# A change to a kernel

A Trainium2 kernel in Tile for eight cores. Each change is traced through the code before it is run; then its result is given, and at the end why.

## The inputs

From the reference program:

~~~python
kernel_name = 'mk_flamingo_gated_d1_seqx_r4_44239e'
~~~

The reference program's inputs, by name, type and shape, before any split over the cores:

~~~text
x: bfloat16 [16, 128, 256]
ctx_1024: bfloat16 [16, 128, 256]
g_xattn: bfloat16 [1]
g_ffn: bfloat16 [1]
L0_ffn_router_w: bfloat16 [256, 8]
L0_ffn_w1: bfloat16 [8, 256, 1024]
L0_ffn_b1: bfloat16 [8, 1024]
L0_ffn_w2: bfloat16 [8, 1024, 256]
L0_ffn_b2: bfloat16 [8, 256]
~~~

## The kernel

This version passes the check below.

~~~python
import numpy as np
import ml_dtypes
import concourse.bass as bass
import concourse.tile as tile
from concourse import libnrt, mybir
BF = mybir.dt.bfloat16
F32 = mybir.dt.float32
U32 = mybir.dt.uint32
I32 = mybir.dt.int32
ACTF = mybir.ActivationFunctionType
ALU = mybir.AluOpType
P = 128
D = 256
S = 128
NB = 2
E = 8
H = 1024
HC = 8
C = 64
BIG = 256.0
EPS = 1e-5
CORES = ("core_a", "core_b", "hbm")
def input_shard_spec():
    return {"x": (CORES, None, None), "ctx_1024": (CORES, None, None)}
def _tables():
    heads, hd = 16, 16
    half = hd // 2
    gam = 1.0 - np.exp(np.linspace(np.log(1.0 / 32.0), np.log(1.0 / 512.0), heads))
    base = (np.arange(0, hd, 2, dtype=np.float64) + 0.4 * hd) / (1.4 * hd)
    pos = np.arange(S, dtype=np.float64)
    scale = base[None, :] ** (pos / 512.0)[:, None]
    inv = 1.0 / 10000.0 ** (np.arange(half, dtype=np.float64) / half)
    ang = pos[:, None] * inv[None, :]
    sgn = np.tile(np.array([-1.0, 1.0]), half)
    dec = gam[None, :] ** (pos - 64.0)[:, None]
    out = []
    for down in (True, False):
        sc = 1.0 / scale if down else scale
        dc = 1.0 / dec if down else dec
        cos = np.repeat(np.cos(ang) * sc, 2, axis=-1)
        sin = np.repeat(np.sin(ang) * sc, 2, axis=-1) * sgn[None, :]
        out.append((dc[:, :, None] * cos[:, None, :]).reshape(S, D))
        out.append((dc[:, :, None] * sin[:, None, :]).reshape(S, D))
    return out
def _bf(a):
    return np.ascontiguousarray(a.astype(np.float32)).astype(ml_dtypes.bfloat16)
def _pack(cols):
    off, pos, parts = {}, 0, []
    for k, v in cols.items():
        off[k] = (pos, v.shape[1])
        parts.append(v)
        pos += v.shape[1]
        if pos % 2:
            parts.append(np.zeros((P, 1)))
            pos += 1
    return np.concatenate(parts, axis=1), off
def _consts():
    p = np.arange(P)
    ml = p % 64
    a = {}
    a["ident"] = np.eye(P)
    ev = ((p // 16) % 2 == 0).astype(np.float64)[:, None]
    a["even"] = np.concatenate([ev, 1.0 - ev], axis=1)
    a["causal"] = (ml[:, None] <= np.arange(64)[None, :]).astype(np.float64)
    a["bdiag"] = (p[:, None] // 16 == p[None, :] // 16).astype(np.float64)
    b = {}
    b["tri"] = (p[:, None] < p[None, :]).astype(np.float64) - BIG * np.eye(P)
    b["iota8"] = np.tile(np.arange(E, dtype=np.float64)[None, :], (P, 1))
    return _pack(a), _pack(b)
def kernel(tc, ins, outs):
    nc = tc.nc
    (ca, offa), (cb, offb) = _consts()
    tabs = _tables()
    tk_dram = nc.inline_tensor(_bf(np.concatenate(tabs[0:2], axis=1)), name="rope_k")
    ca = np.concatenate([ca] + tabs[2:4], axis=1)
    ca_dram = nc.inline_tensor(_bf(ca), name="const_a")
    cb_dram = nc.inline_tensor(_bf(cb), name="const_b")
    with tc.sbuf_pool(name="sb", bufs=1) as sb:
        fin = [sb.tile([P, D], BF, name=f"fin{b}") for b in range(NB)]
        every = [sb.tile([P, 8, D], BF, name=f"every{b}") for b in range(NB)]
        rx = [sb.tile([P, 8, 2 * C], BF, name=f"rx{b}") for b in range(NB)]
        yr = [sb.tile([P, 2, 8, C], BF, name=f"yr{b}") for b in range(NB)]
        crx = sb.tile([1, 8, NB], I32, name="crx")
        shared = [t[:] for t in (*every, *rx, *yr, crx)]
        with tc.collective(replica_groups=[list(range(8))], shared_outs=shared, sems=9) as cc:
            with tc.manual_schedule():
                _compute(tc, cc, sb, ins, fin, rx, yr, crx, offa, offb, ca, cb, tk_dram, ca_dram, cb_dram)
            _gather(tc, cc, outs[0], fin, every)
def _gather(tc, cc, out, fin, every):
    nc = tc.nc
    sems = cc.sems[5:9]
    ov = out.rearrange("(r b) s d -> b s r d", r=8)
    for arm in tc.SwitchCoreId([mybir.EngineType.Pool, mybir.EngineType.SP], n=256):
        me = arm.logical % 8
        phys = [libnrt.logical_to_physical_core_id(arm.logical - me + r, arm.node_id_4, trn_type="TRN2") for r in range(8)]
        assert phys[me] == arm.pa.phys
        mask = [libnrt.get_dma_mask_from_physical(p, phys[0]) for p in phys]
        full = max(bin(m).count("1") for m in mask)
        far = [int(bin(m).count("1") < full) for m in mask]
        if me == 0:
            for b in range(NB):
                nc.sync.dma_start(out=ov[b, :, 0, :], in_=fin[b][:])
            for b in range(NB):
                for f in (1, 0):
                    rs_ = [r for r in range(1, 8) if far[r] == f]
                    lo, hi = rs_[0], rs_[-1] + 1
                    assert rs_ == list(range(lo, hi))
                    cc.wait_inc(sems[2 * f + b], sum(bin(mask[r]).count("1") for r in rs_), acquire=[every[b][:, lo:hi, :]])
                    nc.sync.dma_start(out=ov[b, :, lo:hi, :], in_=every[b][:, lo:hi, :])
        else:
            pa = libnrt.PhysicalAddress.from_phys(phys[0], node_id=arm.node_id_4)
            for b in range(NB):
                cc.remote_dma(every[b][:, me, :], fin[b][:], remote_sem=sems[2 * far[me] + b], pid=pa.pnc, routing_id=pa.rid,
                              dma_engine_mask=mask[me])
def _compute(tc, cc, sb, ins, fin, rx, yr, crx, offa, offb, ca, cb, tk_dram, ca_dram, cb_dram):
    nc = tc.nc
    x, ctx = ins["x"], ins["ctx_1024"]
    xs = sb.tile([P, NB, D], BF, name="xs")
    nc.sync.dma_start(out=xs[:], in_=x.rearrange("b s d -> s b d"))
    tk = sb.tile([P, 2, D], BF, name="tk")
    nc.scalar.dma_start(out=tk[:], in_=tk_dram[:].rearrange("p (a d) -> p a d", a=2))
    gx = sb.tile([P, 2], BF, name="gx")
    cx = sb.tile([P, NB, D], BF, name="cx")
    nc.sync.dma_start(out=cx[:], in_=ctx.rearrange("b s d -> s b d"))
    nc.scalar.dma_start(out=gx[:, 0:1], in_=ins["g_xattn"].rearrange("(o n) -> o n", o=1).to_broadcast([P, 1]))
    cat = sb.tile([P, ca.shape[1]], BF, name="cat")
    tq = cat[:, ca.shape[1] - 2 * D:].rearrange("p (a d) -> p a d", a=2)
    nc.sync.dma_start(out=cat[:], in_=ca_dram[:])
    wr = sb.tile([P, 2, E], BF, name="wr")
    b1r = sb.tile([P, P], BF, name="b1r")
    cbt = sb.tile([P, cb.shape[1]], BF, name="cbt")
    nc.vector.memset(b1r[64:128, :], 0.0)
    nc.gpsimd.dma_start(out=wr[:], in_=ins["L0_ffn_router_w"].rearrange("(c p) e -> p c e", p=P))
    nc.gpsimd.dma_start(out=cbt[:], in_=cb_dram[:])
    nc.scalar.dma_start(out=gx[:, 1:2], in_=ins["g_ffn"].rearrange("(o n) -> o n", o=1).to_broadcast([P, 1]))
    nc.gpsimd.dma_start(out=b1r[0:64, :], in_=ins["L0_ffn_b1"].rearrange("e (c p) -> (e c) p", p=P))
    nc.gpsimd.dma_start(out=b1r[64:80, :], in_=ins["L0_ffn_b2"].rearrange("e (c p) -> (e c) p", p=P))
    mine_p = nc.gpsimd.partition_id()
    mine = nc.sync.partition_id()
    w1 = sb.tile([P, 2, H], BF, name="w1")
    w2 = sb.tile([P, HC, D], BF, name="w2")
    nc.sync.dma_start(out=w1[:], in_=ins["L0_ffn_w1"][bass.ds(mine, 1)].rearrange("o (c p) h -> p (o c) h", p=P))
    nc.sync.dma_start(out=w2[:], in_=ins["L0_ffn_w2"][bass.ds(mine, 1)].rearrange("o (c p) d -> p (o c) d", p=P))
    def cv(k):
        if k in offa:
            o, n = offa[k]
            return cat[:, o:o + n]
        o, n = offb[k]
        return cbt[:, o:o + n]
    nc.scalar.preload_act_table(ACTF.Gelu)
    ones = sb.tile([P, P], BF, name="ones")
    iotac = sb.tile([P, C], BF, name="iotac")
    dum = sb.tile([P, P], BF, name="dum")
    nc.vector.memset(dum[:], 0.0)
    mhalf = sb.tile([P, NB], F32, name="mhalf")
    nc.vector.memset(mhalf[:], -0.5)
    nc.vector.memset(ones[:], 1.0)
    hT = [sb.tile([P, HC, 8, C], BF, name=f"hT{b}") for b in range(NB)]
    yT = [sb.tile([P, 8, 2, C], BF, name=f"yT{b}") for b in range(NB)]
    def spin(bank, n, w=512):
        for _ in range(n):
            nc.tensor.matmul(bank[:, 0:w], lhsT=dum[:], rhs=dum[:, 0:1].to_broadcast([P, w]), start=True, stop=True, skip_group_check=True)
    tg = sb.tile([P, 2], F32, name="tg")
    nc.scalar.activation(tg[:, 0:1], gx[:, 0:1], ACTF.Tanh)
    bst = sb.tile([P, NB, 6], F32, name="bst")
    mv = sb.tile([P, NB, 2], F32, name="mv")
    rs = sb.tile([P, NB], F32, name="rs")
    ve = sb.tile([P, NB], F32, name="ve")
    rsg = sb.tile([P, NB], F32, name="rsg")
    for b in range(NB):
        nc.vector.bn_stats(bst[:, b, :], xs[:, b, :])
    for b in range(NB):
        nc.vector.bn_aggr(mv[:, b, :], bst[:, b, :])
    nc.vector.tensor_scalar(ve[:], mv[:, :, 1], EPS, None, ALU.add)
    nc.gpsimd.tensor_tensor(rs[:], ve[:], mhalf[:], ALU.pow)
    nc.gpsimd.tensor_tensor(rsg[:], rs[:], tg[:, 0:1].to_broadcast([P, NB]), ALU.mult)
    ev = sb.tile([P, 2], F32, name="ev")
    nc.gpsimd.tensor_copy(ev[:], cv("even"))
    nc.gpsimd.iota(iotac[:], pattern=[[1, C]], base=-int(BIG), channel_multiplier=0, allow_small_or_imprecise_dtypes=True)
    def pairs(ap):
        return ap.rearrange("p (i two) -> p i two", two=2)
    def rope(pr, src, tab, b):
        nc.vector.tensor_tensor(pr[b][:, 0, :], src, tab[:, 0, :], ALU.mult)
        nc.vector.tensor_tensor(pairs(pr[b][:, 1, :]), pairs(src)[:, :, ::-1], pairs(tab[:, 1, :]), ALU.mult)
    kp = [sb.tile([P, 2, D], BF, name=f"kp{b}") for b in range(NB)]
    qp = [sb.tile([P, 2, D], BF, name=f"qp{b}") for b in range(NB)]
    xc = [sb.tile([P, D], BF, name=f"xc{b}") for b in range(NB)]
    for b in range(NB):
        rope(kp, cx[:, b, :], tk, b)
    for b in range(NB):
        nc.vector.tensor_scalar(xc[b][:], xs[:, b, :], mv[:, b, 0:1], rsg[:, b:b + 1], ALU.subtract, ALU.mult)
    for b in range(NB):
        rope(qp, xc[b][:], tq, b)
    kT = sb.tile([P, 4, P], BF, name="kT")
    qT = [sb.tile([P, 2, 2, P], BF, name=f"qT{b}") for b in range(NB)]
    sm = [[sb.tile([P, 4, 64], BF, name=f"sm{b}{r}") for r in range(4)] for b in range(NB)]
    stt = sb.tile([P, 4, P], BF, name="stt")
    x1 = [sb.tile([P, D], BF, name=f"x1_{b}") for b in range(NB)]
    bst2 = sb.tile([P, NB, 6], F32, name="bst2")
    mv2 = sb.tile([P, NB, 2], F32, name="mv2")
    rs2 = sb.tile([P, NB], F32, name="rs2")
    ve2 = sb.tile([P, NB], F32, name="ve2")
    whl = sb.tile([P, 2, 2, E], BF, name="whl")
    with tc.psum_pool(name="psa", bufs=1) as psa:
        def bank(k, w=512):
            return psa.tile([P, w], F32, name=k, tag="s", bufs=4)
        o = [psa.tile([P, D], F32, name=f"o{b}", tag=f"o{b}") for b in range(NB)]
        def tp(k, shape, nm, dt=F32):
            return psa.tile(shape, dt, name=nm, tag=f"tp{k}")
        def turn(dst, pr, c):
            cs = slice(c * P, (c + 1) * P)
            nc.tensor.matmul(dst, lhsT=pr[:, 0, cs], rhs=cv("ident"), start=True, stop=False)
            nc.tensor.matmul(dst, lhsT=pr[:, 1, cs], rhs=cv("ident"), start=False, stop=True)
        spin(bank("wet"), 8)
        tpk = psa.tile([P, 4, P], F32, name="tpk", tag="s", bufs=4)
        for b in range(NB):
            for c in range(2):
                turn(tpk[:, 2 * b + c, :], kp[b], c)
        nc.scalar.copy(kT[:], tpk[:])
        st = psa.tile([P, 4, P], F32, name="st", tag="s", bufs=4)
        for b in range(NB):
            for c in range(2):
                cs = slice(c * P, (c + 1) * P)
                nc.tensor.matmul(st[:, 2 * b + c, :], lhsT=kp[b][0:64, 0, cs], rhs=cx[0:64, b, cs], start=True, stop=False)
                nc.tensor.matmul(st[:, 2 * b + c, :], lhsT=kp[b][0:64, 1, cs], rhs=cx[0:64, b, cs], start=False, stop=True)
        nc.vector.tensor_tensor(stt[:], st[:], cv("bdiag").unsqueeze(1).to_broadcast([P, 4, P]), ALU.mult)
        tpq = [tp(b, [P, 2, P], f"tpq{b}") for b in range(NB)]
        for b in range(NB):
            for c in range(2):
                turn(tpq[b][:, c, :], qp[b], c)
        for b in range(NB):
            nc.tensor.matmul(o[b][:], lhsT=cv("ident"), rhs=xs[:, b, :], start=True, stop=False, skip_group_check=True)
        wm = psa.tile([P, E], F32, name="wm", tag="s", bufs=4)
        for c in range(2):
            nc.tensor.matmul(wm[:], lhsT=ones, rhs=wr[:, c, :], start=(c == 0), stop=(c == 1))
        for par in range(2):
            nc.scalar.activation(qT[0][:, :, par, :], tpq[0][:], ACTF.Copy, scale=ev[:, par:par + 1])
        nc.vector.tensor_scalar(qT[1][:, :, 1, :], tpq[1][:], ev[:, 1:2], None, ALU.mult)
        nc.scalar.activation(qT[1][:, :, 0, :], tpq[1][:], ACTF.Copy, scale=ev[:, 0:1])
        for t in range(2):
            nc.gpsimd.memset(yT[t][:], 0.0)
        b1T = sb.tile([P, P], F32, name="b1T")
        wmm = sb.tile([P, E], F32, name="wmm")
        wcf = sb.tile([P, 2, E], F32, name="wcf")
        nc.scalar.activation(wmm[:], wm[:], ACTF.Copy, scale=1.0 / D)
        nc.scalar.activation(tg[:, 1:2], gx[:, 1:2], ACTF.Tanh)
        spin(bank("wet"), 4)
        sps = [[None] * 4 for _ in range(NB)]
        def score(b, r):
            if b == 1 and r < 2:
                sps[b][r] = tp(r, [P, 4, 64], f"sps{b}{r}")
            else:
                sps[b][r] = psa.tile([P, 4, 64], F32, name=f"sps{b}{r}", tag="s", bufs=4)
            for c in range(2):
                for blk in range(2):
                    nc.tensor.matmul(
                        sps[b][r][64 * blk:64 * blk + 64, 2 * c:2 * c + 2, :],
                        lhsT=kT[32 * r:32 * r + 32, 2 * b + c, 64 * blk:64 * blk + 64],
                        rhs=qT[b][32 * r:32 * r + 32, c, :, 64 * blk:64 * blk + 64],
                        start=True, stop=True)
        def past(b):
            for c in range(2):
                for par in range(2):
                    nc.tensor.matmul(o[b][64:128, c * P:(c + 1) * P], lhsT=qT[b][:, c, par, 64:128], rhs=stt[:, 2 * b + c, :],
                                     start=False, stop=False, skip_group_check=True)
        for r in range(4):
            score(0, r)
        for r in range(2):
            score(1, r)
        past(0)
        past(1)
        for r in range(2, 4):
            score(1, r)
        cau = cv("causal").unsqueeze(1).to_broadcast([P, 4, 64])
        for b, r in ((0, 1), (0, 2), (1, 0), (1, 1), (1, 2)):
            nc.scalar.copy(sm[b][r][:], sps[b][r][:])
        for b, r in ((0, 0), (0, 3)):
            nc.vector.tensor_tensor(sm[b][r][:], sps[b][r][:], cau, ALU.mult)
        nc.gpsimd.tensor_tensor(sm[0][1][:], sm[0][1][:], cau, ALU.mult)
        nc.vector.tensor_tensor(sm[0][2][:], sm[0][2][:], cau, ALU.mult)
        nc.vector.tensor_tensor(sm[1][0][:], sm[1][0][:], cau, ALU.mult)
        nc.vector.tensor_tensor(sm[1][3][:], sps[1][3][:], cau, ALU.mult)
        nc.gpsimd.tensor_tensor(sm[1][1][:, 0:2, :], sm[1][1][:, 0:2, :], cau[:, 0:2, :], ALU.mult)
        nc.vector.tensor_tensor(sm[1][2][:], sm[1][2][:], cau, ALU.mult)
        nc.vector.tensor_tensor(sm[1][1][:, 2:4, :], sm[1][1][:, 2:4, :], cau[:, 2:4, :], ALU.mult)
        def attend(b, rows):
            for r in rows:
                for c in range(2):
                    for par in range(2):
                        h = c * 8 + r * 2 + par
                        for blk in range(2):
                            nc.tensor.matmul(
                                o[b][64 * blk:64 * blk + 64, h * 16:h * 16 + 16],
                                lhsT=sm[b][r][64 * blk:64 * blk + 64, 2 * c + par, :],
                                rhs=cx[64 * blk:64 * blk + 64, b, h * 16:h * 16 + 16],
                                start=False, stop=True, skip_group_check=True)
        nc.gpsimd.tensor_tensor(wcf[:], wr[:], wmm[:].unsqueeze(1).to_broadcast([P, 2, E]), ALU.subtract)
        nc.gpsimd.tensor_copy(whl[:, 0, :, :], wcf[:])
        nc.gpsimd.tensor_tensor(whl[:, 1, :, :], wcf[:], whl[:, 0, :, :], ALU.subtract)
        attend(0, (0, 3, 2, 1))
        xtp, x1T = [None] * NB, [None] * NB
        nc.scalar.copy(x1[0][:], o[0][:])
        attend(1, (0, 3))
        nc.vector.bn_stats(bst2[:, 0, :], x1[0][:])
        def turn_x1(b):
            xtp[b] = tp(b, [P, 2, P], f"xtp{b}", BF)
            x1T[b] = sb.tile([P, 2, P], BF, name=f"x1T{b}")
            for c in range(2):
                nc.tensor.transpose(xtp[b][:, c, :], x1[b][:, c * P:(c + 1) * P], cv("ident"))
            nc.scalar.copy(x1T[b][:], xtp[b][:])
        attend(1, (2, 1))
        nc.scalar.copy(x1[1][:], o[1][:])
        spin(bank("wet"), 1)
        turn_x1(0)
        spin(bank("wet"), 1, 384)
        nc.vector.bn_aggr(mv2[:, 0, :], bst2[:, 0, :])
        nc.vector.bn_stats(bst2[:, 1, :], x1[1][:])
        turn_x1(1)
        b1p = psa.tile([P, P], BF, name="b1p", tag="s", bufs=4)
        nc.tensor.transpose(b1p[:], b1r[:], cv("ident"))
        nc.scalar.copy(b1T[:], b1p[:])
        bown = sb.tile([P, HC + 2], F32, name="bown")
        nc.gpsimd.tensor_copy(bown[:, 0:HC], b1T[:, bass.ds(mine_p * HC, HC)])
        nc.gpsimd.tensor_copy(bown[:, HC:HC + 2], b1T[:, bass.ds(mine_p * 2 + E * HC, 2)])
        spin(bank("wet"), 1)
        nc.vector.bn_aggr(mv2[:, 1, :], bst2[:, 1, :])
        nc.vector.tensor_scalar(ve2[:], mv2[:, :, 1], EPS, None, ALU.add)
        ngm = sb.tile([P, 1], F32, name="ngm")
        nc.gpsimd.tensor_scalar(ngm[:], mv2[:, 1, 0:1], -1.0, None, ALU.mult)
        nc.gpsimd.tensor_tensor(rs2[:], ve2[:], mhalf[:], ALU.pow)
        xn = [sb.tile([P, D], BF, name=f"xn{b}") for b in range(NB)]
        lg = [tp(0, [P, E], "lg0"), psa.tile([P, E], F32, name="lg1", tag="s", bufs=4)]
        for b in range(NB):
            k = 0
            for c in range(2):
                for hl in range(2):
                    nc.tensor.matmul(lg[b][:], lhsT=x1T[b][:, c, :], rhs=whl[:, hl, c, :], start=(k == 0), stop=(k == 3))
                    k += 1
        ops = [psa.tile([P, D], F32, name=f"ops{b}", tag=f"o{b}") for b in range(NB)]
        for b in range(NB):
            nc.tensor.matmul(ops[b][:], lhsT=cv("ident"), rhs=x1[b][:], start=True, stop=False, skip_group_check=True)
        spin(bank("wet"), 2)
        m8 = sb.tile([P, NB, 8], F32, name="m8")
        i8 = sb.tile([P, NB, 8], U32, name="i8")
        def top(b):
            nc.vector.max(m8[:, b, :], lg[b][:])
            nc.vector.max_index(i8[:, b, :], m8[:, b, :], lg[b][:])
        s12 = sb.tile([P, NB, 2, E], BF, name="s12")
        rk = [tp(1, [P, E], "rk0"), psa.tile([P, E], F32, name="rk1", tag="s", bufs=4)]
        for b in range(NB):
            top(b)
            nc.vector.tensor_tensor(s12[:, b], cv("iota8").unsqueeze(1).to_broadcast([P, 2, E]),
                                    i8[:, b, 0:2].unsqueeze(2).to_broadcast([P, 2, E]), ALU.is_equal)
            for k in range(2):
                nc.tensor.matmul(rk[b][:], lhsT=cv("tri"), rhs=s12[:, b, k, :], start=(k == 0), stop=(k == 1))
        ct = psa.tile([1, NB, E], F32, name="ct", tag="s", bufs=4)
        for k in range(2):
            nc.tensor.matmul(ct[:], lhsT=ones[:, 0:1], rhs=s12[:, :, k, :], start=(k == 0), stop=(k == 1))
        spin(bank("wet"), 2)
        nmr = sb.tile([P, 1], F32, name="nmr")
        nc.gpsimd.tensor_tensor(nmr[:], ngm[:], rs2[:, 1:2], ALU.mult)
        nc.vector.tensor_scalar(xn[0][:], x1[0][:], mv2[:, 0, 0:1], rs2[:, 0:1], ALU.subtract, ALU.mult)
        nc.scalar.activation(xn[1][:], x1[1][:], ACTF.Identity, bias=nmr[:], scale=rs2[:, 1:2])
        pes, xds = [None] * NB, [None] * NB
        ctx_ = sb.tile([1, 8, NB], I32, name="ctx_")
        cni = sb.tile([1, 1], I32, name="cni")
        cnr = sb.tile([1, NB], I32, name="cnr")
        def disp(b):
            pes[b] = sb.tile([P, E, C], BF, name=f"pes{b}")
            nc.vector.tensor_tensor(pes[b][:], iotac.unsqueeze(1).to_broadcast([P, E, C]),
                                    rk[b].unsqueeze(2).to_broadcast([P, E, C]), ALU.is_equal)
            xds[b] = sb.tile([P, E, 2 * C], BF, name=f"xds{b}")
            for c in range(2):
                xd = psa.tile([P, E, C], F32, name="xd", tag="s", bufs=4)
                nc.tensor.matmul(xd[:], lhsT=xn[b][:, c * P:(c + 1) * P], rhs=pes[b][:], start=True, stop=True)
                dst = xds[b][:, :, c * C:(c + 1) * C]
                if c == 0:
                    nc.scalar.activation(dst, xd[:], ACTF.Copy)
                else:
                    nc.vector.tensor_copy(dst, xd[:])
        def a2a(dst, src, k):
            return cc.remote_dma_broadcast_einops(dst, src, remote_sem=cc.sems[k], rearrange="R p S f -> S p R f")
        nc.vector.tensor_scalar(ctx_[:].rearrange("o e b -> o b e"), ct[:], 1.0, float(C), ALU.max, ALU.min)
        nc.vector.reduce_max(cni[:], ct[:].rearrange("o b e -> o (b e)"), axis=mybir.AxisListType.X)
        incs = [None] * 5
        incs[4] = a2a(crx[:], ctx_[:], 4)
        disp(0)
        incs[0] = a2a(rx[0][:], xds[0][:], 0)
        disp(1)
        incs[1] = a2a(rx[1][:], xds[1][:], 1)
        dl = sb.tile([P, NB], F32, name="dl")
        nc.gpsimd.tensor_tensor(dl[:], m8[:, :, 0], m8[:, :, 1], ALU.subtract)
        nc.gpsimd.tensor_tensor(dl[:], dl[:], rs2[:], ALU.mult)
        th = sb.tile([P, NB], F32, name="th")
        nc.scalar.activation(th[:], dl[:], ACTF.Tanh, scale=0.5)
        wt = sb.tile([P, NB, 2], F32, name="wt")
        nc.gpsimd.tensor_scalar(wt[:, :, 0], th[:], 0.5, 0.5, ALU.mult, ALU.add)
        nc.gpsimd.tensor_scalar(wt[:, :, 1], th[:], -0.5, 0.5, ALU.mult, ALU.add)
        nc.gpsimd.tensor_scalar(wt[:], wt[:], tg[:, 1:2], None, ALU.mult)
        d12 = sb.tile([P, NB, 2, E], F32, name="d12")
        nc.gpsimd.tensor_tensor(d12[:], s12[:], wt[:].unsqueeze(3).to_broadcast([P, NB, 2, E]), ALU.mult)
        gt = sb.tile([P, NB, E], BF, name="gt")
        nc.gpsimd.tensor_tensor(gt[:], d12[:, :, 0, :], d12[:, :, 1, :], ALU.add)
        pesg, pts = [None] * NB, [None] * NB
        for b in range(NB):
            pesg[b] = sb.tile([P, E, C], BF, name=f"pesg{b}")
            nc.gpsimd.tensor_tensor(pesg[b][:], pes[b][:], gt[:, b, :].unsqueeze(2).to_broadcast([P, E, C]), ALU.mult)
        cc.wait_inc(cc.sems[4], incs[4], acquire=[crx[:]])
        nc.vector.reduce_max(cnr[:], crx[:].rearrange("o r b -> o b r"), axis=mybir.AxisListType.X)
        most = nc.alloc_registers("most", engines=[mybir.EngineType.PE, mybir.EngineType.Activation, mybir.EngineType.DVE, mybir.EngineType.SP])
        s64, s128 = {}, {}
        for eng in (nc.tensor, nc.scalar, nc.vector):
            k = {v: eng.alloc_register(f"k{v}") for v in (1, 8, C, 2 * C)}
            for v, r in k.items():
                eng.reg_mov(r, v)
            n = [eng.alloc_register(f"n{b}") for b in range(NB)]
            eng.load(n, cnr[0:1, :])
            one = (k[1], k[1])
            for b in range(NB):
                sr = [eng.shape_register(2 * b + i) for i in range(2)]
                eng.move_shape(sr, [[(k[1], n[b]), (k[w], k[8]), one, one] for w in (C, 2 * C)])
                s64[eng, b], s128[eng, b] = sr
        for eng in (nc.tensor, nc.scalar, nc.vector, nc.sync):
            eng.load([r for r in most if r.engine == eng.engine], cni[0:1, :])
        over = nc.snap(most, donate=True, min_val=0, max_val=NB * P)
        def turn_sel(b):
            ptp = psa.tile([P, 4, P], BF, name="ptp", tag="s", bufs=4)
            for q in range(4):
                nc.tensor.transpose(ptp[:, q, :], pesg[b][:, 2 * q:2 * q + 2, :].rearrange("p e c -> p (e c)"), cv("ident"))
            pts[b] = sb.tile([P, 4, P], BF, name=f"pts{b}")
            nc.vector.tensor_copy(pts[b][:], ptp[:])
        yp = [None] * 2
        def mm1(b, hc):
            hp = psa.tile([P, 8, C], F32, name="hp", tag="s", bufs=4)
            for c in range(2):
                nc.tensor.matmul(hp[:].shape_from_register(s64[nc.tensor, b]), lhsT=w1[:, c, hc * P:(hc + 1) * P],
                                 rhs=rx[b][:, :, c * C:(c + 1) * C].shape_from_register(s128[nc.tensor, b]), start=(c == 0), stop=(c == 1))
            sh = s64[nc.scalar, b]
            nc.scalar.activation(hT[b][:, hc].shape_from_register(sh), hp[:].shape_from_register(sh), ACTF.Gelu, bias=bown[:, hc:hc + 1])
        def mm2(b, hc):
            sh = s64[nc.tensor, b]
            for c in range(2):
                if hc == 0:
                    yp[c] = tp(c, [P, 8, C], f"yp{c}")
                nc.tensor.matmul(yp[c][:].shape_from_register(sh), lhsT=w2[:, hc, c * P:(c + 1) * P], rhs=hT[b][:, hc].shape_from_register(sh),
                                 start=(hc == 0), stop=(hc == HC - 1))
            if hc == HC - 1:
                for c in range(2):
                    nc.vector.tensor_scalar(yT[b][:, :, c, :].shape_from_register(s128[nc.vector, b]), yp[c][:].shape_from_register(s64[nc.vector, b]),
                                            bown[:, HC + c:HC + c + 1], None, ALU.add)
                incs[2 + b] = cc.remote_dma_broadcast_einops(yr[b][:], yT[b][:], remote_sem=cc.sems[2 + b], rearrange="R p S c s -> S p c R s")
        def comb(b):
            cc.wait_inc(cc.sems[2 + b], incs[2 + b], acquire=[yr[b][:]])
            ytp = psa.tile([P, 4, D], BF, name="ytp", tag="s", bufs=4)
            yss = sb.tile([P, 4, D], BF, name=f"yss{b}")
            yv = yr[b][:].rearrange("p c (q two) s -> p q c (two s)", two=2)
            for q in range(4):
                for c in range(2):
                    nc.tensor.transpose(ytp[:, q, c * P:(c + 1) * P], yv[:, q, c], cv("ident"))
                if q == 1:
                    nc.scalar.copy(yss[:, 0:2, :], ytp[:, 0:2, :])
            nc.vector.tensor_copy(yss[:, 2:4, :], ytp[:, 2:4, :])
            for q in range(4):
                nc.tensor.matmul(ops[b][:], lhsT=pts[b][:, q, :], rhs=yss[:, q, :], start=False, stop=(q == 3), skip_group_check=True)
            if b == 0:
                nc.scalar.copy(fin[0][:], ops[0][:])
            else:
                nc.vector.tensor_copy(fin[1][:], ops[1][:])
        def dense():
            def ring(shape, nm, dt=F32):
                return psa.tile(shape, dt, name=nm, tag="s", bufs=4)
            b2 = sb.tile([E, D], BF, name="b2")
            nc.scalar.dma_start(out=b2[:], in_=ins["L0_ffn_b2"][:, :])
            gtp = ring([E, NB * P], "gtp", BF)
            for b in range(NB):
                nc.tensor.transpose(gtp[:, b * P:(b + 1) * P], gt[:, b, :], cv("ident"))
            gT = sb.tile([E, NB * P], BF, name="gT")
            nc.scalar.copy(gT[:], gtp[:])
            for b in range(NB):
                nc.tensor.matmul(ops[b][:], lhsT=cv("ident"), rhs=x1[b][:], start=True, stop=False, skip_group_check=True)
                nc.tensor.matmul(ops[b][:], lhsT=gT[:, b * P:(b + 1) * P], rhs=b2[:], start=False, stop=False, skip_group_check=True)
            xnT = sb.tile([P, 2, NB * P], BF, name="xnT")
            tx = ring([P, 2, NB * P], "tx", BF)
            for c in range(2):
                for b in range(NB):
                    nc.tensor.transpose(tx[:, c, b * P:(b + 1) * P], xn[b][:, c * P:(c + 1) * P], cv("ident"))
            nc.scalar.copy(xnT[:], tx[:])
            gf = sb.tile([P, NB, E], F32, name="gf")
            nc.vector.tensor_copy(gf[:], gt[:])
            hd = sb.tile([P, HC, NB * P], BF, name="hd")
            for e in range(E):
                u1 = sb.tile([P, 2, H], BF, name="u1", bufs=2)
                u2 = sb.tile([P, HC, D], BF, name="u2", bufs=2)
                nc.scalar.dma_start(out=u1[:], in_=ins["L0_ffn_w1"][e].rearrange("(c p) h -> p c h", p=P))
                nc.scalar.dma_start(out=u2[:], in_=ins["L0_ffn_w2"][e].rearrange("(c p) d -> p c d", p=P))
                for hc in range(HC):
                    hq = ring([P, NB * P], "hq")
                    for c in range(2):
                        nc.tensor.matmul(hq[:], lhsT=u1[:, c, hc * P:(hc + 1) * P], rhs=xnT[:, c, :], start=(c == 0), stop=(c == 1))
                    nc.scalar.activation(hd[:, hc, :], hq[:], ACTF.Gelu, bias=b1T[:, e * HC + hc:e * HC + hc + 1])
                for b in range(NB):
                    yq = ring([P, D], "yq")
                    for hc in range(HC):
                        nc.tensor.matmul(yq[:], lhsT=hd[:, hc, b * P:(b + 1) * P], rhs=u2[:, hc, :], start=(hc == 0), stop=(hc == HC - 1))
                    yd = sb.tile([P, D], BF, name="yd", bufs=2)
                    nc.vector.tensor_scalar(yd[:], yq[:], gf[:, b, e:e + 1], None, ALU.mult)
                    nc.tensor.matmul(ops[b][:], lhsT=cv("ident"), rhs=yd[:], start=False, stop=(e == E - 1), skip_group_check=True)
            nc.scalar.copy(fin[0][:], ops[0][:])
            nc.vector.tensor_copy(fin[1][:], ops[1][:])
        turn_sel(0)
        turn_sel(1)
        steps = [(b, hc) for b in range(NB) for hc in range(HC)]
        lag = 2
        for i in range(len(steps) + lag):
            if i < len(steps):
                if steps[i][1] == 0:
                    b = steps[i][0]
                    cc.wait_inc(cc.sems[b], incs[b], acquire=[rx[b][:]])
                mm1(*steps[i])
            if i >= lag:
                mm2(*steps[i - lag])
            if i == 14:
                comb(0)
        comb(1)
        with tc.If(over > C):
            dense()
~~~

## The check

Each version is built for the chip and then run in the instruction-level simulator with its race detector on. The run must end, and the outputs must be finite and agree with the reference within bounds. A version can fail by a data race, a semaphore race, a deadlock, NaN or inf, wrong values, a read of memory that it has not written, or a refusal by the build. The simulator fills memory that was never written with NaN and refuses most reads of bytes that still belong to an earlier tile. Tile gives a tile its slot at its first write; tiles of one tag take their slots in the order in which the code first writes them, while other ready work may be reordered; a deadlock over slots is found when the kernel is built.

## Change 1, to the kernel above

~~~diff
--- before.py
+++ after.py
@@ -79,16 +79,16 @@
         fin = [sb.tile([P, D], BF, name=f"fin{b}") for b in range(NB)]
         every = [sb.tile([P, 8, D], BF, name=f"every{b}") for b in range(NB)]
         rx = [sb.tile([P, 8, 2 * C], BF, name=f"rx{b}") for b in range(NB)]
-        yr = [sb.tile([P, 2, 8, C], BF, name=f"yr{b}") for b in range(NB)]
-        crx = sb.tile([1, 8, NB], I32, name="crx")
-        shared = [t[:] for t in (*every, *rx, *yr, crx)]
-        with tc.collective(replica_groups=[list(range(8))], shared_outs=shared, sems=9) as cc:
+        yr = [[sb.tile([P, 8, C], BF, name=f"yr{b}{c}") for c in range(2)] for b in range(NB)]
+        crx = sb.tile([1, 8, NB], F32, name="crx")
+        shared = [t[:] for t in (*every, *rx, *yr[0], *yr[1], crx)]
+        with tc.collective(replica_groups=[list(range(8))], shared_outs=shared, sems=11) as cc:
             with tc.manual_schedule():
                 _compute(tc, cc, sb, ins, fin, rx, yr, crx, offa, offb, ca, cb, tk_dram, ca_dram, cb_dram)
             _gather(tc, cc, outs[0], fin, every)
 def _gather(tc, cc, out, fin, every):
     nc = tc.nc
-    sems = cc.sems[5:9]
+    sems = cc.sems[7:11]
     ov = out.rearrange("(r b) s d -> b s r d", r=8)
     for arm in tc.SwitchCoreId([mybir.EngineType.Pool, mybir.EngineType.SP], n=256):
         me = arm.logical % 8
@@ -156,7 +156,7 @@
     nc.vector.memset(mhalf[:], -0.5)
     nc.vector.memset(ones[:], 1.0)
     hT = [sb.tile([P, HC, 8, C], BF, name=f"hT{b}") for b in range(NB)]
-    yT = [sb.tile([P, 8, 2, C], BF, name=f"yT{b}") for b in range(NB)]
+    yT = [[sb.tile([P, 8, C], BF, name=f"yT{b}{c}") for c in range(2)] for b in range(NB)]
     def spin(bank, n, w=512):
         for _ in range(n):
             nc.tensor.matmul(bank[:, 0:w], lhsT=dum[:], rhs=dum[:, 0:1].to_broadcast([P, w]), start=True, stop=True, skip_group_check=True)
@@ -237,8 +237,9 @@
             nc.scalar.activation(qT[0][:, :, par, :], tpq[0][:], ACTF.Copy, scale=ev[:, par:par + 1])
         nc.vector.tensor_scalar(qT[1][:, :, 1, :], tpq[1][:], ev[:, 1:2], None, ALU.mult)
         nc.scalar.activation(qT[1][:, :, 0, :], tpq[1][:], ACTF.Copy, scale=ev[:, 0:1])
-        for t in range(2):
-            nc.gpsimd.memset(yT[t][:], 0.0)
+        for b in range(NB):
+            for c in range(2):
+                nc.gpsimd.memset(yT[b][c][:], 0.0)
         b1T = sb.tile([P, P], F32, name="b1T")
         wmm = sb.tile([P, E], F32, name="wmm")
         wcf = sb.tile([P, 2, E], F32, name="wcf")
@@ -319,14 +320,10 @@
         b1p = psa.tile([P, P], BF, name="b1p", tag="s", bufs=4)
         nc.tensor.transpose(b1p[:], b1r[:], cv("ident"))
         nc.scalar.copy(b1T[:], b1p[:])
-        bown = sb.tile([P, HC + 2], F32, name="bown")
-        nc.gpsimd.tensor_copy(bown[:, 0:HC], b1T[:, bass.ds(mine_p * HC, HC)])
-        nc.gpsimd.tensor_copy(bown[:, HC:HC + 2], b1T[:, bass.ds(mine_p * 2 + E * HC, 2)])
         spin(bank("wet"), 1)
         nc.vector.bn_aggr(mv2[:, 1, :], bst2[:, 1, :])
         nc.vector.tensor_scalar(ve2[:], mv2[:, :, 1], EPS, None, ALU.add)
-        ngm = sb.tile([P, 1], F32, name="ngm")
-        nc.gpsimd.tensor_scalar(ngm[:], mv2[:, 1, 0:1], -1.0, None, ALU.mult)
+        ngm = sb.tile([P, NB], F32, name="ngm")
         nc.gpsimd.tensor_tensor(rs2[:], ve2[:], mhalf[:], ALU.pow)
         xn = [sb.tile([P, D], BF, name=f"xn{b}") for b in range(NB)]
         lg = [tp(0, [P, E], "lg0"), psa.tile([P, E], F32, name="lg1", tag="s", bufs=4)]
@@ -339,7 +336,6 @@
         ops = [psa.tile([P, D], F32, name=f"ops{b}", tag=f"o{b}") for b in range(NB)]
         for b in range(NB):
             nc.tensor.matmul(ops[b][:], lhsT=cv("ident"), rhs=x1[b][:], start=True, stop=False, skip_group_check=True)
-        spin(bank("wet"), 2)
         m8 = sb.tile([P, NB, 8], F32, name="m8")
         i8 = sb.tile([P, NB, 8], U32, name="i8")
         def top(b):
@@ -347,6 +343,9 @@
             nc.vector.max_index(i8[:, b, :], m8[:, b, :], lg[b][:])
         s12 = sb.tile([P, NB, 2, E], BF, name="s12")
         rk = [tp(1, [P, E], "rk0"), psa.tile([P, E], F32, name="rk1", tag="s", bufs=4)]
+        nmr = sb.tile([P, NB], F32, name="nmr")
+        nc.gpsimd.tensor_tensor(ngm[:], mv2[:, :, 0], rs2[:], ALU.mult)
+        nc.gpsimd.tensor_scalar(nmr[:], ngm[:], -1.0, None, ALU.mult)
         for b in range(NB):
             top(b)
             nc.vector.tensor_tensor(s12[:, b], cv("iota8").unsqueeze(1).to_broadcast([P, 2, E]),
@@ -356,38 +355,50 @@
         ct = psa.tile([1, NB, E], F32, name="ct", tag="s", bufs=4)
         for k in range(2):
             nc.tensor.matmul(ct[:], lhsT=ones[:, 0:1], rhs=s12[:, :, k, :], start=(k == 0), stop=(k == 1))
-        spin(bank("wet"), 2)
-        nmr = sb.tile([P, 1], F32, name="nmr")
-        nc.gpsimd.tensor_tensor(nmr[:], ngm[:], rs2[:, 1:2], ALU.mult)
-        nc.vector.tensor_scalar(xn[0][:], x1[0][:], mv2[:, 0, 0:1], rs2[:, 0:1], ALU.subtract, ALU.mult)
-        nc.scalar.activation(xn[1][:], x1[1][:], ACTF.Identity, bias=nmr[:], scale=rs2[:, 1:2])
-        pes, xds = [None] * NB, [None] * NB
-        ctx_ = sb.tile([1, 8, NB], I32, name="ctx_")
+        pes = [sb.tile([P, E, C], BF, name=f"pes{b}") for b in range(NB)]
+        xds = [sb.tile([P, E, 2 * C], BF, name=f"xds{b}") for b in range(NB)]
+        csend = sb.tile([1, 8, NB], F32, name="csend")
         cni = sb.tile([1, 1], I32, name="cni")
-        cnr = sb.tile([1, NB], I32, name="cnr")
-        def disp(b):
-            pes[b] = sb.tile([P, E, C], BF, name=f"pes{b}")
-            nc.vector.tensor_tensor(pes[b][:], iotac.unsqueeze(1).to_broadcast([P, E, C]),
-                                    rk[b].unsqueeze(2).to_broadcast([P, E, C]), ALU.is_equal)
-            xds[b] = sb.tile([P, E, 2 * C], BF, name=f"xds{b}")
-            for c in range(2):
-                xd = psa.tile([P, E, C], F32, name="xd", tag="s", bufs=4)
-                nc.tensor.matmul(xd[:], lhsT=xn[b][:, c * P:(c + 1) * P], rhs=pes[b][:], start=True, stop=True)
-                dst = xds[b][:, :, c * C:(c + 1) * C]
-                if c == 0:
-                    nc.scalar.activation(dst, xd[:], ACTF.Copy)
-                else:
-                    nc.vector.tensor_copy(dst, xd[:])
+        cnf = sb.tile([1, 5, NB], F32, name="cnf")
+        cnr = sb.tile([1, 5, NB], I32, name="cnr")
+        def normal(b):
+            nc.scalar.activation(xn[b][:], x1[b][:], ACTF.Identity, bias=nmr[:, b:b + 1], scale=rs2[:, b:b + 1])
+        def sel(eng, b, src, h):
+            es = slice(4 * h, 4 * h + 4)
+            eng.tensor_tensor(pes[b][:, es, :], iotac.unsqueeze(1).to_broadcast([P, 4, C]), src[:, es].unsqueeze(2).to_broadcast([P, 4, C]), ALU.is_equal)
+        def disp(b, h):
+            es = slice(4 * h, 4 * h + 4)
+            xd = psa.tile([P, 2, 4, C], F32, name="xd", tag="s", bufs=4)
+            for c in range(2):
+                nc.tensor.matmul(xd[:, c], lhsT=xn[b][:, c * P:(c + 1) * P], rhs=pes[b][:, es, :], start=True, stop=True)
+            nc.scalar.activation(xds[b][:, es, 0:C], xd[:, 0], ACTF.Copy)
+            if b == 0 and h == 0:
+                nc.scalar.activation(xds[b][:, es, C:2 * C], xd[:, 1], ACTF.Copy)
+            else:
+                nc.vector.tensor_copy(xds[b][:, es, C:2 * C], xd[:, 1])
         def a2a(dst, src, k):
             return cc.remote_dma_broadcast_einops(dst, src, remote_sem=cc.sems[k], rearrange="R p S f -> S p R f")
-        nc.vector.tensor_scalar(ctx_[:].rearrange("o e b -> o b e"), ct[:], 1.0, float(C), ALU.max, ALU.min)
-        nc.vector.reduce_max(cni[:], ct[:].rearrange("o b e -> o (b e)"), axis=mybir.AxisListType.X)
-        incs = [None] * 5
-        incs[4] = a2a(crx[:], ctx_[:], 4)
-        disp(0)
+        normal(0)
+        nc.scalar.activation(csend[:].rearrange("o e b -> o b e"), ct[:], ACTF.Copy)
+        normal(1)
+        sel(nc.vector, 0, rk[0], 0)
+        sel(nc.vector, 0, rk[0], 1)
+        incs = [None] * 7
+        sel(nc.vector, 1, rk[1], 0)
+        incs[2] = a2a(crx[:], csend[:], 2)
+        spin(bank("wet"), 1)
+        for h in range(2):
+            disp(0, h)
+        sel(nc.vector, 1, rk[1], 1)
         incs[0] = a2a(rx[0][:], xds[0][:], 0)
-        disp(1)
+        for h in range(2):
+            disp(1, h)
         incs[1] = a2a(rx[1][:], xds[1][:], 1)
+        spin(bank("wet"), 5)
+        bown = sb.tile([P, HC + 2], F32, name="bown")
+        nc.gpsimd.tensor_copy(bown[:, 0:HC], b1T[:, bass.ds(mine_p * HC, HC)])
+        nc.gpsimd.tensor_copy(bown[:, HC:HC + 2], b1T[:, bass.ds(mine_p * 2 + E * HC, 2)])
+        nc.vector.reduce_max(cni[:], csend[:].rearrange("o e b -> o (e b)"), axis=mybir.AxisListType.X)
         dl = sb.tile([P, NB], F32, name="dl")
         nc.gpsimd.tensor_tensor(dl[:], m8[:, :, 0], m8[:, :, 1], ALU.subtract)
         nc.gpsimd.tensor_tensor(dl[:], dl[:], rs2[:], ALU.mult)
@@ -401,71 +412,77 @@
         nc.gpsimd.tensor_tensor(d12[:], s12[:], wt[:].unsqueeze(3).to_broadcast([P, NB, 2, E]), ALU.mult)
         gt = sb.tile([P, NB, E], BF, name="gt")
         nc.gpsimd.tensor_tensor(gt[:], d12[:, :, 0, :], d12[:, :, 1, :], ALU.add)
-        pesg, pts = [None] * NB, [None] * NB
-        for b in range(NB):
-            pesg[b] = sb.tile([P, E, C], BF, name=f"pesg{b}")
-            nc.gpsimd.tensor_tensor(pesg[b][:], pes[b][:], gt[:, b, :].unsqueeze(2).to_broadcast([P, E, C]), ALU.mult)
-        cc.wait_inc(cc.sems[4], incs[4], acquire=[crx[:]])
-        nc.vector.reduce_max(cnr[:], crx[:].rearrange("o r b -> o b r"), axis=mybir.AxisListType.X)
+        cc.wait_inc(cc.sems[2], incs[2], acquire=[crx[:]])
+        nc.vector.tensor_reduce(cnf[:, 0:4, :], crx[:].rearrange("o (q two) b -> o q b two", two=2), axis=mybir.AxisListType.X, op=ALU.max)
+        nc.vector.tensor_reduce(cnf[:, 4, :], cnf[:, 0:4, :].rearrange("o q b -> o b q"), axis=mybir.AxisListType.X, op=ALU.max)
+        nc.vector.tensor_scalar(cnr[:], cnf[:], 1.0, float(C), ALU.max, ALU.min)
+        pe, act, dve = nc.tensor, nc.scalar, nc.vector
         most = nc.alloc_registers("most", engines=[mybir.EngineType.PE, mybir.EngineType.Activation, mybir.EngineType.DVE, mybir.EngineType.SP])
-        s64, s128 = {}, {}
-        for eng in (nc.tensor, nc.scalar, nc.vector):
-            k = {v: eng.alloc_register(f"k{v}") for v in (1, 8, C, 2 * C)}
+        shp = {}
+        def shapes(eng, qs):
+            k = {v: eng.alloc_register(f"k{v}") for v in (1, 2, 8, C, 2 * C)}
             for v, r in k.items():
                 eng.reg_mov(r, v)
-            n = [eng.alloc_register(f"n{b}") for b in range(NB)]
-            eng.load(n, cnr[0:1, :])
+            n = [eng.alloc_register(f"n{i}") for i in range(len(qs) * NB)]
+            eng.load(n, cnr[0:1, qs[0]:qs[-1] + 1, :].rearrange("o q b -> o (q b)"))
             one = (k[1], k[1])
-            for b in range(NB):
-                sr = [eng.shape_register(2 * b + i) for i in range(2)]
-                eng.move_shape(sr, [[(k[1], n[b]), (k[w], k[8]), one, one] for w in (C, 2 * C)])
-                s64[eng, b], s128[eng, b] = sr
-        for eng in (nc.tensor, nc.scalar, nc.vector, nc.sync):
+            for i, q in enumerate(qs):
+                for b in range(NB):
+                    strides = (C, 2 * C) if eng is pe else (C,)
+                    sr = [eng.shape_register(2 * (2 * i + b) + t) for t in range(len(strides))]
+                    eng.move_shape(sr, [[(k[1], n[2 * i + b]), (k[t], k[2 if q < 4 else 8]), one, one] for t in strides])
+                    shp[eng, b, q] = sr
+        shapes(pe, range(5))
+        shapes(act, [4])
+        shapes(dve, [4])
+        for eng in (pe, act, dve, nc.sync):
             eng.load([r for r in most if r.engine == eng.engine], cni[0:1, :])
         over = nc.snap(most, donate=True, min_val=0, max_val=NB * P)
+        pesg = [sb.tile([P, E, C], BF, name=f"pesg{b}") for b in range(NB)]
+        pts = [sb.tile([P, 4, P], BF, name=f"pts{b}") for b in range(NB)]
         def turn_sel(b):
+            nc.vector.tensor_tensor(pesg[b][:], pes[b][:], gt[:, b, :].unsqueeze(2).to_broadcast([P, E, C]), ALU.mult)
             ptp = psa.tile([P, 4, P], BF, name="ptp", tag="s", bufs=4)
             for q in range(4):
                 nc.tensor.transpose(ptp[:, q, :], pesg[b][:, 2 * q:2 * q + 2, :].rearrange("p e c -> p (e c)"), cv("ident"))
-            pts[b] = sb.tile([P, 4, P], BF, name=f"pts{b}")
             nc.vector.tensor_copy(pts[b][:], ptp[:])
         yp = [None] * 2
+        def spans(k):
+            return [(0, 8, 4)] if k == 0 else [(2 * q, 2 * q + 2, q) for q in range(4)]
         def mm1(b, hc):
             hp = psa.tile([P, 8, C], F32, name="hp", tag="s", bufs=4)
             for c in range(2):
-                nc.tensor.matmul(hp[:].shape_from_register(s64[nc.tensor, b]), lhsT=w1[:, c, hc * P:(hc + 1) * P],
-                                 rhs=rx[b][:, :, c * C:(c + 1) * C].shape_from_register(s128[nc.tensor, b]), start=(c == 0), stop=(c == 1))
-            sh = s64[nc.scalar, b]
+                for lo, hi, q in spans(c):
+                    s64, s128 = shp[pe, b, q]
+                    nc.tensor.matmul(hp[:, lo:hi].shape_from_register(s64), lhsT=w1[:, c, hc * P:(hc + 1) * P],
+                                     rhs=rx[b][:, lo:hi, c * C:(c + 1) * C].shape_from_register(s128), start=(c == 0), stop=(c == 1), skip_group_check=True)
+            sh = shp[act, b, 4][0]
             nc.scalar.activation(hT[b][:, hc].shape_from_register(sh), hp[:].shape_from_register(sh), ACTF.Gelu, bias=bown[:, hc:hc + 1])
-        def mm2(b, hc):
-            sh = s64[nc.tensor, b]
-            for c in range(2):
-                if hc == 0:
-                    yp[c] = tp(c, [P, 8, C], f"yp{c}")
-                nc.tensor.matmul(yp[c][:].shape_from_register(sh), lhsT=w2[:, hc, c * P:(c + 1) * P], rhs=hT[b][:, hc].shape_from_register(sh),
-                                 start=(hc == 0), stop=(hc == HC - 1))
+        def mm2(b, c, hc):
+            if hc == 0:
+                yp[c] = tp(c, [P, 8, C], f"yp{c}")
+            for lo, hi, q in spans(hc):
+                sh = shp[pe, b, q][0]
+                nc.tensor.matmul(yp[c][:, lo:hi].shape_from_register(sh), lhsT=w2[:, hc, c * P:(c + 1) * P],
+                                 rhs=hT[b][:, hc, lo:hi].shape_from_register(sh), start=(hc == 0), stop=(hc == HC - 1), skip_group_check=True)
             if hc == HC - 1:
-                for c in range(2):
-                    nc.vector.tensor_scalar(yT[b][:, :, c, :].shape_from_register(s128[nc.vector, b]), yp[c][:].shape_from_register(s64[nc.vector, b]),
-                                            bown[:, HC + c:HC + c + 1], None, ALU.add)
-                incs[2 + b] = cc.remote_dma_broadcast_einops(yr[b][:], yT[b][:], remote_sem=cc.sems[2 + b], rearrange="R p S c s -> S p c R s")
-        def comb(b):
-            cc.wait_inc(cc.sems[2 + b], incs[2 + b], acquire=[yr[b][:]])
-            ytp = psa.tile([P, 4, D], BF, name="ytp", tag="s", bufs=4)
-            yss = sb.tile([P, 4, D], BF, name=f"yss{b}")
-            yv = yr[b][:].rearrange("p c (q two) s -> p q c (two s)", two=2)
+                sh = shp[dve, b, 4][0]
+                nc.vector.tensor_scalar(yT[b][c][:].shape_from_register(sh), yp[c][:].shape_from_register(sh), bown[:, HC + c:HC + c + 1], None, ALU.add)
+                k = 3 + 2 * b + c
+                incs[k] = a2a(yr[b][c][:], yT[b][c][:], k)
+        def comb(b, c):
+            k = 3 + 2 * b + c
+            cc.wait_inc(cc.sems[k], incs[k], acquire=[yr[b][c][:]])
+            ytp = psa.tile([P, 4, P], BF, name="ytp", tag="s", bufs=4)
+            yss = sb.tile([P, 4, P], BF, name=f"yss{b}{c}")
             for q in range(4):
-                for c in range(2):
-                    nc.tensor.transpose(ytp[:, q, c * P:(c + 1) * P], yv[:, q, c], cv("ident"))
-                if q == 1:
-                    nc.scalar.copy(yss[:, 0:2, :], ytp[:, 0:2, :])
+                nc.tensor.transpose(ytp[:, q, :], yr[b][c][:, 2 * q:2 * q + 2, :].rearrange("p e s -> p (e s)"), cv("ident"))
+            nc.scalar.copy(yss[:, 0:2, :], ytp[:, 0:2, :])
             nc.vector.tensor_copy(yss[:, 2:4, :], ytp[:, 2:4, :])
+            cs = slice(c * P, (c + 1) * P)
             for q in range(4):
-                nc.tensor.matmul(ops[b][:], lhsT=pts[b][:, q, :], rhs=yss[:, q, :], start=False, stop=(q == 3), skip_group_check=True)
-            if b == 0:
-                nc.scalar.copy(fin[0][:], ops[0][:])
-            else:
-                nc.vector.tensor_copy(fin[1][:], ops[1][:])
+                nc.tensor.matmul(ops[b][:, cs], lhsT=pts[b][:, q, :], rhs=yss[:, q, :], start=False, stop=(q == 3), skip_group_check=True)
+            nc.vector.tensor_copy(fin[b][:, cs], ops[b][:, cs])
         def dense():
             def ring(shape, nm, dt=F32):
                 return psa.tile(shape, dt, name=nm, tag="s", bufs=4)
@@ -507,20 +524,23 @@
                     nc.tensor.matmul(ops[b][:], lhsT=cv("ident"), rhs=yd[:], start=False, stop=(e == E - 1), skip_group_check=True)
             nc.scalar.copy(fin[0][:], ops[0][:])
             nc.vector.tensor_copy(fin[1][:], ops[1][:])
-        turn_sel(0)
-        turn_sel(1)
-        steps = [(b, hc) for b in range(NB) for hc in range(HC)]
         lag = 2
-        for i in range(len(steps) + lag):
-            if i < len(steps):
-                if steps[i][1] == 0:
-                    b = steps[i][0]
-                    cc.wait_inc(cc.sems[b], incs[b], acquire=[rx[b][:]])
-                mm1(*steps[i])
-            if i >= lag:
-                mm2(*steps[i - lag])
-            if i == 14:
-                comb(0)
-        comb(1)
+        for b in range(NB):
+            cc.wait_inc(cc.sems[b], incs[b], acquire=[rx[b][:]])
+            for i in range(HC + lag):
+                if i < HC:
+                    mm1(b, i)
+                if i >= lag:
+                    mm2(b, 0, i - lag)
+                    if b == 0:
+                        mm2(b, 1, i - lag)
+                if b == 0 and i in (5, 7):
+                    turn_sel((i - 5) // 2)
+                if b == 1 and i in (7, 8):
+                    comb(0, i - 7)
+        for hc in range(HC):
+            mm2(1, 1, hc)
+        comb(1, 0)
+        comb(1, 1)
         with tc.If(over > C):
             dense()
~~~

### Trace

1. The hunks in order.
 - `yr` becomes four tiles [P, 8, C]; `crx` becomes F32; sems go 9 to 11 and the gather uses 7:11.
 - `yT` becomes four tiles, each memset on gpsimd.
 - The `bown` copies move behind the dispatch; `ngm` and `nmr` become [P, NB].
 - Two spins go. `disp` is split into expert halves with one `xd` bank for both feature chunks. Counts travel as `csend` (F32) and are clamped by the receiver.
 - Five counts per batch (four rank pairs and the maximum) feed shape registers: 20 on PE, two on each of ACT and DVE.
 - `mm1`, `mm2` use `spans`; `mm2` and `comb` are split by c; `pesg` moves to DVE.
 - The main loop is reordered.

2. Semaphores. Index 0 and 1 serve `rx`, 2 serves `crx`, and `k = 3 + 2 * b + c` gives 3, 4, 5, 6. The gather takes `cc.sems[7:11]`. The eleven indices are disjoint, and `incs = [None] * 7` covers 0 to 6. Each of 0 to 6 has one send and one `wait_inc`. The flattened list `*yr[0], *yr[1]` puts all four receive tiles into `shared_outs`. No two waits share an increment.

3. Counts. `ct` is [1, NB, E]; the ACT copy writes `csend` through the view "o e b -> o b e", so `csend[0, e, b]` is the count for expert e. Destination S is e, thus `crx[0, r, b]` is what rank r sends here. The first reduce gives [1, 4, NB], the maximum over ranks 2q and 2q+1; the second reads those four as [1, 2, 4] and writes row 4. `tensor_scalar` clamps to 1..64 and casts to I32. All ten cells of `cnr` are written before the loads. `cni` reads unclamped `csend`, so `over > C` still sees an overflow.

4. Shape registers. PE loads `cnr[0:1, 0:5, :]` flattened, so `n[2*i+b]` is (q=i, b). Indices are `2 * (2 * i + b) + t`: 0 to 19, all distinct. Dims are (1, n), (64 or 128, 2 or 8), and the key 2 is in `k`. ACT and DVE load row 4 only and use indices 0 and 2. Is 20 too many? The Trainium skill does not say how many exist, and no printed line bounds it; this stays a residual risk and not a finding.

5. `normal`. `ngm` = mean × rs2 after `rs2` on gpsimd, `nmr` = −ngm, and Identity computes x·rs2 + nmr, the same value as (x − mean)·rs2. The ACT pointers [P, 1] are F32 in SBUF. The moved `bown` is written before the first `mm1` activation reads it, and `b1T` before `bown`.

6. `sel` and `disp`. `sel` has one SBUF and one PSUM input on DVE, which the PSUM page's limit of one PSUM tensor input allows. `xd` is 2·4·64·4 = 2048 bytes, one bank. The second matmul with `start=True` clears the bank's bits but not its data, and the first half is already complete with no later add, so nothing is lost. ACT reads `xd[:, 0]` and DVE `xd[:, 1]` of one bank; can these collide? The tile layer serialises two engines on one bank of one tensor, so it closes. All eight experts in `xds[b]` are filled by h = 0 and 1.

7. Ring "s", four slots. First writes run lg1, rk1, ct, wet, xd(0,0), xd(0,1), xd(1,0), xd(1,1), wet, hp. `rk[1]` is last read by `sel(nc.vector, 1, rk[1], 1)`, which DVE meets after its copy of xd(0,1). If slots went strictly round, xd(0,1) would take rk1's slot and DVE would wait on itself. Does that happen? In the old order lg1, wet, rk1, ct, wet, xd, xd the second xd also falls four tiles after rk1, with rk1's last read in `disp(1)` behind the DVE copy of that xd; strict rotation would have hung that passing version. Slots come from a free pool, and when xd(0,1) is first written lg1, ct, wet and xd(0,0) have all their readers ahead in the code, so a slot can be free with only rk1 held.

8. `mm1`. Trip hc = 0: c = 0 uses `(0, 8, 4)`, start=True, writing 8 segments of n4 columns. c = 1 uses four pairs with n_q ≤ n4, start=False: bits are set there, so it adds. ACT reads n4 columns, all written. Columns between n_q and n4 lack the c = 1 half, but there `rx` holds zeros (no `pes` column is set), so the missing product is 0.

9. `mm2`. hc = 0 overwrites n4 columns in 8 segments; hc 1 to 7 add on n_q columns. Columns beyond n_q hold a finite partial value. These slots have all-zero rows in `pts`, so the combine multiplies them by 0. `yp[0]` and `yp[1]` lie in separate tags, hence separate banks, and no second `start=True` falls into an open group. Past n4 `yT` keeps its memset zeros, so the send carries no unwritten byte.

10. Loop. b = 0: i = 0, 1 run `mm1` only; i = 2 starts `mm2(0, 0, 0)` and `mm2(0, 1, 0)`; i = 5 and 7 run `turn_sel(0)`, `turn_sel(1)`; i = 9 finishes both halves and sends k = 3, 4. b = 1: i = 2 rewrites `yp[0]`, freed by the DVE add of batch 0; i = 7, 8 run `comb(0, 0)`, `comb(0, 1)` on sends already issued. k = 5 is sent at i = 9, `mm2(1, 1, hc)` then sends 6, and `comb(1, 0)`, `comb(1, 1)` follow. Every core has this order, and each send precedes its wait, so no cycle forms between cores. `pesg` needs `gt`, written earlier by gpsimd.

11. `comb`. `yr[b][c][:, 2q:2q+2, :]` is 128 contiguous slots; the transpose gives slots × features in bf16, `ytp` is 1024 bytes. The two copies cover q 0–1 and 2–3. `ops[b][:, cs]` adds onto the residual placed with start=True. DVE reads `ops[0][:, 0:128]` while PE later writes columns 128:256 of that bank: same tensor, so ordered. Both halves of `fin` are written before the gather. `dense` still has gt, xn, b1T and x1.

12. Weighing. No failing line was found. The riskiest new access is the add over pairs in `hp` and `yp` with counts narrower than the first write; `n_q` ≤ `n4` by the second `tensor_reduce`, and zero `pts` rows close it. Unproved are the 20 shape registers and the ten-register load. The forecast is a pass.

Verdict before the run: it passes the check (chance of passing: 79 in 100).

### Result

The version passed the check.

## Why change 1 passed

A near version read memory that it had not written, or went out of bounds:

~~~text
concourse.bass_interp.WorkerFailure: Worker process crashed during simulation: 1 (exit code 1), 2 (exit code 1), 3 (exit code 1), 4 (exit code 1), 5 (exit code 1), 6 (exit code 1), 7 (exit code 1), 8 (exit code 1)
Worker 1 raised RuntimeError: Attempt to read data for psum tensor hp_580 (id: 38) accessed memory that's potentially conflicting with
- xd_496 (line 371, id: 34)
(The other workers' errors are in this exception's `raised`, and on stderr.)
~~~

From that version to this one:

~~~diff
--- before.py
+++ after.py
@@ -448,13 +448,13 @@
             nc.vector.tensor_copy(pts[b][:], ptp[:])
         yp = [None] * 2
-        def spans(hc):
-            return [(0, 8, 4)] if hc == 0 else [(2 * q, 2 * q + 2, q) for q in range(4)]
+        def spans(k):
+            return [(0, 8, 4)] if k == 0 else [(2 * q, 2 * q + 2, q) for q in range(4)]
         def mm1(b, hc):
             hp = psa.tile([P, 8, C], F32, name="hp", tag="s", bufs=4)
-            for lo, hi, q in spans(hc):
-                for c in range(2):
+            for c in range(2):
+                for lo, hi, q in spans(c):
                     s64, s128 = shp[pe, b, q]
                     nc.tensor.matmul(hp[:, lo:hi].shape_from_register(s64), lhsT=w1[:, c, hc * P:(hc + 1) * P],
-                                     rhs=rx[b][:, lo:hi, c * C:(c + 1) * C].shape_from_register(s128), start=(c == 0), stop=(c == 1))
+                                     rhs=rx[b][:, lo:hi, c * C:(c + 1) * C].shape_from_register(s128), start=(c == 0), stop=(c == 1), skip_group_check=True)
             sh = shp[act, b, 4][0]
             nc.scalar.activation(hT[b][:, hc].shape_from_register(sh), hp[:].shape_from_register(sh), ACTF.Gelu, bias=bown[:, hc:hc + 1])
~~~

The delicate place is the Gelu activation in `mm1`: it reads `hp[:]` through the shape of `shp[act, b, 4]`, so n4 columns in all eight segments. The PE must have written every one of them.

In this version `for lo, hi, q in spans(c):` gives c = 0 the single span (0, 8, 4) in every trip. That matmul, with `start=True`, writes exactly what ACT reads. The c = 1 pair matmuls then add on n_q ≤ n4 columns. The columns they skip face zero `rx` slots, because no `pes` column selects them.

The near version called `spans(hc)`. From hc = 1 on, both chunks were written pair by pair, on n_q columns only. Where n_q < n4, ACT read bytes last written by an earlier tile of tag "s". The message names that pair: `hp_580` read while the bytes still belong to `xd_496`. It does not name the trip; hc ≥ 1 is likely, since at hc = 0 the near version also wrote n4 columns.

The deciding rule comes from the check: most reads of bytes still belonging to an earlier tile are refused, and this read by ACT was. In `mm2` the wide span at hc = 0 covers, in the same way, what the DVE add reads. On a chip (not run), `mm2` for hc ≥ 1 reads only n_q columns of `hT`, so the near version's stale columns would not be used.

The trace in hindsight. The forecast was right. Step 8 decided it, with "ACT reads n4 columns, all written", and step 9 did the same for `yp`. Step 8 opens with "Trip hc = 0", but `spans(c)` does not depend on hc, so its reading holds for all eight trips.

Step 7 rested partly on an inference about the slot allocator, drawn from the passing version; the pass settles that no slot deadlock was found. Step 4 left open whether 20 PE shape registers exist; the build and simulator accepted them, which shows nothing about a chip.

To carry over. When matmul widths become per-group counts while the reader keeps the maximum count, check for every new tile that some matmul first writes the full width the reader takes.
